# Convolutional attention, image normalisation, token attention and a top-two expert layer

A Trainium2 kernel in raw Bass, and a series of changes to it. Each change is traced through the code, then its result is given.

The kernel runs four stages in turn: a convolutional attention, an image norm, a token attention and an expert layer that picks two of eight experts per token. Tokens are worked in `NCH` = 8 chunks of `CH` = 512, with the first and last trips mostly peeled around an engine loop. Many operands are split into a high and a low part, and `split_product` adds three matmuls to form one product. In `experts`, the tensor engine transposes the chunk's weights into `ps_t`, the scalar engine copies them to `weight_t[0:E, :]`, `low_weights(g)` on the vector engine (among the lines left out) waits for `wt_high` at `g + 1` and raises `wt_ready`, and `spread_weight` broadcasts each expert's row into one of `YR` = 2 banks. Within a stage, engines are ordered against each other only by counted semaphores, and `need` leaves out a wait whose count is a Python integer of zero or less.

## The inputs

The reference program's inputs, by name, type and shape:

~~~text
x: float32 [16, 128, 16, 16]
L0_conv_Wq: float32 [128, 128, 3, 3]
L0_conv_Wk: float32 [128, 128, 3, 3]
L0_conv_Wv: float32 [128, 128, 3, 3]
L0_conv_Wc: float32 [128, 128, 3, 3]
L0_conv_gamma: float32 [128]
L0_conv_beta: float32 [128]
L1_attn_wq_s: float32 [128, 128]
L1_attn_wk_s: float32 [128, 128]
L1_attn_wv_r: float32 [128, 32]
L1_attn_wq_r: float32 [128, 128]
L1_attn_wk_ret: float32 [16, 16]
L1_attn_w_out: float32 [128, 128]
L1_ffn_Wg: float32 [128, 8]
L1_ffn_W1: float32 [8, 128, 512]
L1_ffn_W2: float32 [8, 512, 128]
~~~

## The kernel

This version passes the check below. Parts that the changes do not touch are left out, as marked.

~~~python
from contextlib import ExitStack
import concourse.bass as bass
from concourse import mybir
F32 = mybir.dt.float32
F32R = mybir.dt.float32r
I32 = mybir.dt.int32
U32 = mybir.dt.uint32
ALU = mybir.AluOpType
ACT = mybir.ActivationFunctionType
AX = mybir.AxisListType
P = 128
NI, HW = 16, 16
PIX = HW * HW
TOK = NI * PIX
PAD = HW + 2
CH = 512
NCH = TOK // CH
G = CH // P
TAPS = [(dy, dx) for dy in range(3) for dx in range(3)]
NEG = -1.0e30
EPS = 1e-5
def f32(ap):
    return ap.bitcast(F32)
def need(eng, semaphore, count):
    if not isinstance(count, int) or count > 0:
        eng.wait_ge(semaphore, count)
def split_product(pe, out, w_h, w_l, x_h, x_l, start, stop):
    pe.matmul(out, w_h, x_h, start=start, stop=False)
    pe.matmul(out, w_h, x_l, start=False, stop=False)
    return pe.matmul(out, w_l, x_h, start=False, stop=stop)
def conv_attention(nc, sb, sem, bank, pad_h, pad_l, resid, virt, ident, wc_h, wc_l, x_chwn, x_cnhw,
                   w_qkv, w_c):
    scale = float(P) ** -0.5
    with ExitStack() as ctx:
# ... lines 35 to 79 left out
        @block.sync
        def _(sp):
            sp.dma_start(w_raw[:, 0], w_qkv[:, 0]).then_inc(w_loaded[0], 16)
            for i in range(4):
                sp.dma_start(x_raw[:, 4 * i:4 * i + 4], x_chwn[:, 4 * i:4 * i + 4]).then_inc(x_loaded[i], 16)
                if i == 0:
                    sp.dma_start(w_raw[:, 1], w_qkv[:, 1]).then_inc(w_loaded[1], 16)
                if i == 1:
                    sp.dma_start(w_raw[:, 2], w_qkv[:, 2]).then_inc(w_loaded[2], 16)
            sp.dma_start(w_raw[:, 3], w_c).then_inc(w_loaded[3], 16)
            sp.dma_start(resid[:, :], x_cnhw).then_inc(late_loaded, 16)
            sp.wait_ge(late_loaded, 16)
        @block.gpsimd
        def _(pool):
            for grid in (grid_h, grid_l):
                pool.memset(f32(grid[:, 0:PAD:PAD - 1, :]), 0.0).then_inc(border_zeroed, 1)
                columns = grid[:, 1:PAD - 1, :].rearrange("p h (c n) -> p h c n", n=NI)
                pool.memset(f32(columns[:, :, 0:PAD:PAD - 1, :]), 0.0).then_inc(border_zeroed, 1)
            pool.memset(ident[:, :], 0.0).then_inc(ident_zeroed, 1)
            pool.memset(mask[:, :], 0.0).then_inc(mask_steps, 1)
            pool.wait_ge(ident_zeroed, 1)
            pool.affine_select(out=ident[:, :], in_=ident[:, :], compare_op=ALU.not_equal, fill=1.0, base=0,
                               pattern=[[-1, P]], channel_multiplier=1).then_inc(ident_ready, 1)
            blocks = mask[:, :].rearrange("p (b n) -> p b n", n=NI)
            pool.wait_ge(mask_steps, 1)
            pool.affine_select(out=blocks, in_=blocks, compare_op=ALU.is_ge, fill=NEG, base=0,
                               pattern=[[-NI, P // NI], [0, NI]], channel_multiplier=1).then_inc(mask_steps, 1)
            pool.wait_ge(mask_steps, 2)
            pool.affine_select(out=blocks, in_=blocks, compare_op=ALU.is_ge, fill=NEG, base=NI - 1,
                               pattern=[[NI, P // NI], [0, NI]], channel_multiplier=-1).then_inc(mask_steps, 1)
        def rows(grid, i):
            return grid[:, 2 * i + 1:2 * i + 3, NI:NI + HW * NI]
        @block.scalar
        def _(act):
            def weight_high(n):
                act.wait_ge(w_loaded[n], 16)
                dst = w_h[:, n] if n < 3 else wc_h[:, :, :]
                nc.scalar.activation(dst, w_raw[:, n], ACT.Copy).then_inc(w_high, 1)
            def x_half(i):
                act.wait_ge(x_loaded[i // 2], 16)
                nc.scalar.activation(rows(grid_h, i), x_raw[:, 2 * i:2 * i + 2], ACT.Copy).then_inc(x_high, 1)
            weight_high(0)
            x_half(0)
            x_half(1)
            weight_high(1)
            x_half(2)
            weight_high(2)
            for i in range(3, NCH):
                x_half(i)
            weight_high(3)
            def copies(c, j):
                act.wait_ge(conv_done[j], c + 1)
                need(act, a_scores, c)
                need(act, v_turned, c)
                nc.scalar.activation(qkv[:, j, :], ps_conv[j][:, :], ACT.Copy).then_inc(conv_copied[j], 1)
            def exponent(c):
                act.wait_ge(shifted, c + 1)
                need(act, probs_ready, c)
                nc.scalar.activation(expd[:, :, :], scores[:, :, :], ACT.Exp, scale=scale).then_inc(a_exp, 1)
            def turn_probs(c):
                act.wait_ge(probs_turned, c + 1)
                need(act, a_out, c)
                nc.scalar.activation(probs_t[:, :, :], ps_pt[:, :].rearrange("p (g n) -> p g n", g=G),
                                     ACT.Copy).then_inc(probs_t_ready, 1)
            for j in range(3):
                copies(0, j)
            def step(c):
                exponent(c)
                copies(c + 1, 0)
                copies(c + 1, 1)
                turn_probs(c)
                copies(c + 1, 2)
            step(0)
            with act.Fori(1, NCH - 1) as c:
                step(c)
            exponent(NCH - 1)
            turn_probs(NCH - 1)
        @block.vector
        def _(dve):
            def weight_low(n):
                dve.wait_ge(w_high, n + 1)
                high, low = (w_h[:, n], w_l[:, n]) if n < 3 else (wc_h[:, :, :], wc_l[:, :, :])
                nc.vector.tensor_tensor(low, w_raw[:, n], f32(high), ALU.subtract).then_inc(w_ready, 1)
            def x_low(i, count=1):
# ... lines 164 to 177 left out
            def turn_v(c):
                dve.wait_ge(v_turned, c + 1)
                need(dve, a_out, c)
                nc.vector.tensor_copy(v_tok[:, :, :], ps_vt[:, :].rearrange("p (g n) -> p g n", g=G)
                                      ).then_inc(v_tok_ready, 1)
            def softmax(c):
                dve.wait_ge(a_scores, c + 1)
                need(dve, a_exp, c)
                nc.vector.tensor_tensor(scores[:, :, :], ps_s[:, :].rearrange("p (g n) -> p g n", g=G),
                                        mask[:, :].unsqueeze(1).broadcast_to([P, G, P]), ALU.add
                                        ).then_inc(masked, 1)
                dve.wait_ge(masked, c + 1)
                nc.vector.tensor_reduce(row_max[:, :], scores[:, :, :], AX.X, ALU.max).then_inc(maxed, 1)
                dve.wait_ge(maxed, c + 1)
                nc.vector.tensor_tensor(scores[:, :, :], scores[:, :, :],
                                        row_max[:, :].unsqueeze(2).broadcast_to([P, G, P]), ALU.subtract
                                        ).then_inc(shifted, 1)
                turn_v(c)
                dve.wait_ge(a_exp, c + 1)
                nc.vector.tensor_reduce(row_sum[:, :], expd[:, :, :], AX.X, ALU.add).then_inc(summed, 1)
                dve.wait_ge(summed, c + 1)
                nc.vector.reciprocal(row_inv[:, :], row_sum[:, :]).then_inc(inverted, 1)
                dve.wait_ge(inverted, c + 1)
                need(dve, probs_turned, c)
                nc.vector.tensor_tensor(probs[:, :, :], expd[:, :, :],
                                        row_inv[:, :].unsqueeze(2).broadcast_to([P, G, P]), ALU.mult
                                        ).then_inc(probs_ready, 1)
            def store_virt(c):
                dve.wait_ge(a_out, c + 1)
                dst = virt[:, :, bass.ds(2 * c, 2), :]
                nc.vector.tensor_copy(dst, ps_o[:, :].rearrange("p (h w n) -> p n h w", h=2, w=HW)
                                      ).then_inc(virt_ready, 1)
            softmax(0)
            store_virt(0)
            with dve.Fori(1, NCH) as c:
                softmax(c)
                store_virt(c)
        @block.tensor
        def _(pe):
            def convolve(c, j):
                pe.wait_ge(x_ready, c + 2)
                need(pe, conv_copied[j], c)
                for t, (dy, dx) in enumerate(TAPS):
                    span = slice(dx * NI, (dx + HW) * NI)
                    last = split_product(pe, ps_conv[j][:, :], w_h[:, j, t, :], w_l[:, j, t, :],
                                         grid_h[:, bass.ds(2 * c + dy, 2), span],
                                         grid_l[:, bass.ds(2 * c + dy, 2), span], t == 0, t == 8)
                last.then_inc(conv_done[j], 1)
            def score(c):
                for j in range(3):
                    pe.wait_ge(conv_copied[j], c + 1)
                need(pe, masked, c)
                for g in range(G):
                    part = slice(g * P, (g + 1) * P)
                    last = pe.matmul(ps_s[:, part], qkv[:, 0, part], qkv[:, 1, part], start=True, stop=True)
                last.then_inc(a_scores, 1)
                need(pe, v_tok_ready, c)
                for g in range(G):
                    part = slice(g * P, (g + 1) * P)
                    last = pe.transpose(ps_vt[:, part], qkv[:, 2, part], ident[:, :])
                last.then_inc(v_turned, 1)
            def turn(c):
                pe.wait_ge(probs_ready, c + 1)
                need(pe, probs_t_ready, c)
                for g in range(G):
                    last = pe.transpose(ps_pt[:, g * P:(g + 1) * P], probs[:, g, :], ident[:, :])
                last.then_inc(probs_turned, 1)
            def attend(c):
                pe.wait_ge(probs_t_ready, c + 1)
                pe.wait_ge(v_tok_ready, c + 1)
                need(pe, virt_ready, c)
                for g in range(G):
                    last = pe.matmul(ps_o[:, g * P:(g + 1) * P], v_tok[:, g, :], probs_t[:, g, :],
                                     start=True, stop=True)
                last.then_inc(a_out, 1)
            pe.wait_ge(border_zeroed, 4)
            pe.wait_ge(ident_ready, 1)
            for j in range(3):
                pe.wait_ge(w_ready, j + 1)
                convolve(0, j)
            def step(c):
                score(c)
                convolve(c + 1, 0)
                turn(c)
                convolve(c + 1, 1)
                attend(c)
                convolve(c + 1, 2)
            step(0)
            with pe.Fori(1, NCH - 1) as c:
                step(c)
            score(NCH - 1)
            turn(NCH - 1)
            attend(NCH - 1)
def image_norm(nc, sb, sem, bank, pad_h, pad_l, virt, gamma, beta, ones, norm_a, norm_b):
    with ExitStack() as ctx:
        stats = sb("stats", [P, NI, 6], where=ctx)
        chan = sb("chan", [P, NI, 2], where=ctx)
# ... lines 275 to 288 left out
        rstd_done = sem("rstd_done")
        block = ctx.enter_context(nc.Block())
        @block.sync
        def _(sp):
            sp.dma_start(gb[:, 0:1], gamma).then_inc(gb_loaded, 16)
            sp.dma_start(gb[:, 1:2], beta).then_inc(gb_loaded, 16)
        @block.gpsimd
        def _(pool):
            pool.memset(power[:, :], -0.5).then_inc(b_consts, 1)
            pool.memset(ones[:, :], 1.0 / P).then_inc(b_consts, 1)
            for pad in (pad_h, pad_l):
                grid = pad[:, :].rearrange("p (n h w) -> p n h w", n=NI, h=PAD)
                pool.memset(f32(grid[:, :, 0:PAD:PAD - 1, :]), 0.0).then_inc(border2_zeroed, 1)
                pool.memset(f32(grid[:, :, 1:PAD - 1, 0:PAD:PAD - 1]), 0.0).then_inc(border2_zeroed, 1)
            pool.wait_ge(b_consts, 2)
            pool.wait_ge(b_steps, 4)
            pool.tensor_tensor(norm_a[:, :], var[:, :], power[:, :], ALU.pow).then_inc(rstd_done, 1)
        @block.vector
        def _(dve):
            for n in range(NI):
                nc.vector.bn_stats(stats[:, n, :], virt[:, n].rearrange("p h w -> p (h w)")).then_inc(stats_done, 1)
            dve.wait_ge(stats_done, NI)
            for n in range(NI):
                nc.vector.bn_aggr(chan[:, n, :], stats[:, n, :]).then_inc(chan_done, 1)
            dve.wait_ge(mean_summed, 1)
            nc.vector.tensor_copy(mu[:, :], bank[0][:, 0:NI]).then_inc(b_steps, 1)
            dve.wait_ge(b_steps, 1)
            nc.vector.tensor_tensor(off[:, :], chan[:, :, 0], mu[:, :], ALU.subtract).then_inc(b_steps, 1)
            dve.wait_ge(b_steps, 2)
            nc.vector.tensor_tensor(spread[:, :], off[:, :], off[:, :], ALU.mult).then_inc(b_steps, 1)
            dve.wait_ge(b_steps, 3)
            nc.vector.tensor_tensor(off[:, :], spread[:, :], chan[:, :, 1], ALU.add).then_inc(var_summed, 1)
            dve.wait_ge(var_summed, 2)
            nc.vector.tensor_scalar(var[:, :], bank[1][:, 0:NI], EPS, None, ALU.add).then_inc(b_steps, 1)
            dve.wait_ge(rstd_done, 1)
            dve.wait_ge(gb_loaded, 32)
            nc.vector.tensor_scalar(norm_a[:, :], norm_a[:, :], gb[:, 0:1], None, ALU.mult).then_inc(b_steps, 1)
            dve.wait_ge(b_steps, 5)
            nc.vector.tensor_tensor(off[:, :], mu[:, :], norm_a[:, :], ALU.mult).then_inc(b_steps, 1)
            dve.wait_ge(b_steps, 6)
            nc.vector.tensor_scalar(norm_b[:, :], off[:, :], -1.0, gb[:, 1:2], ALU.mult, ALU.add).then_inc(b_steps, 1)
        @block.tensor
        def _(pe):
            pe.wait_ge(b_consts, 2)
            pe.wait_ge(chan_done, NI)
            pe.matmul(bank[0][:, 0:NI], ones[:, :], chan[:, :, 0], start=True, stop=True).then_inc(mean_summed, 1)
            pe.wait_ge(var_summed, 1)
            pe.matmul(bank[1][:, 0:NI], ones[:, :], off[:, :], start=True, stop=True).then_inc(var_summed, 1)
def token_attention(nc, sb, sem, bank, pad_h, pad_l, resid, virt, z2_h, z2_l, logits, ident, wc_h, wc_l, norm_a,
                    norm_b, d_wqs, d_wks, d_wvr, d_wqrT, d_wkretT, d_wout, d_wg):
    S, D = 8, 16
    NP = S // 2
    NR = 160
    RV = 34
    RVW = 96
    with ExitStack() as ctx:
# ... lines 345 to 446 left out
        WLOADS = 6
        STACK = 16 * (3 * NP + 3 * S)
        RS, LS = 10, 3
        block = ctx.enter_context(nc.Block())
        def chunk(tensor, g):
            return tensor[:, bass.ds(g * CH, CH)]
        @block.sync
        def _(sp):
            for dst, src in ((wq, d_wqs), (wk, d_wks), (wvr, d_wvr), (wqr_t, d_wqrT), (wout, d_wout), (wg, d_wg)):
                sp.dma_start(dst[:, :], src).then_inc(a_loaded, 16)
            sp.wait_ge(blocks_zeroed, 1)
            for s in range(S):
                at = slice(s * D, (s + 1) * D)
                sp.dma_start(ret_blocks[at, at], d_wkretT).then_inc(blocks_loaded, 16)
            def stack(g, b):
                tok = slice(b * PIX, (b + 1) * PIX)
                if b == 0:
                    sp.wait_ge(q_ready, g + 1)
                else:
                    need(sp, st_done, 2 * S * g)
                for p in range(NP):
                    for slot, part in enumerate((q_h, q_l, q_h)):
                        sp.dma_start(f32(q_stack[32 * slot:32 * slot + 32, p, tok]), f32(part[32 * p:32 * p + 32, tok])
                                     ).then_inc(stacked[b], 16)
                if b == 0:
                    sp.wait_ge(k_ready, g + 1)
                for s in range(S):
                    for slot, part in enumerate((k_h, k_h, k_l)):
                        row = 32 * slot + D * (s % 2)
                        sp.dma_start(f32(k_stack[row:row + D, s, tok]), f32(part[D * s:D * s + D, tok])
                                     ).then_inc(stacked[b], 16)
            def move_max(g, b):
                sp.wait_ge(m_ready, 2 * g + b + 1)
                for p in range(NP):
                    sp.dma_start(f32(q_stack[96:100, p, b * PIX:(b + 1) * PIX]), f32(m_rows[4 * p:4 * p + 4, :])
                                 ).then_inc(m_moved, 16)
            def body(g, last=False):
                move_max(g, 0)
                move_max(g, 1)
                if not last:
                    stack(g + 1, 0)
                    stack(g + 1, 1)
            sp.wait_ge(stack_init, NP + 1)
            stack(0, 0)
            stack(0, 1)
            body(0)
            with sp.Fori(1, NCH - 1) as g:
                body(g)
            body(NCH - 1, last=True)
        @block.gpsimd
        def _(pool):
            pool.memset(ret_blocks[:, :], 0.0).then_inc(blocks_zeroed, 1)
            pool.memset(power[:, :], -0.5).then_inc(c_consts, 1)
            pool.memset(rvx[:, :, 2 * D:RVW], 1.0).then_inc(c_consts, 1)
            pool.memset(f32(k_stack[:, :, :]), 0.0).then_inc(stack_init, 1)
            pool.wait_ge(blocks_zeroed, 1)
            pool.wait_ge(c_consts, 2)
            pool.wait_ge(stack_init, 1)
            pool.memset(one_rows[96:100], 1.0).then_inc(ones_steps, 1)
            pool.wait_ge(ones_steps, 1)
            pool.affine_select(out=one_rows[96:100], in_=one_rows[96:100], compare_op=ALU.is_ge, fill=0.0, base=0,
                               pattern=[[-2, 2], [0, CH]], channel_multiplier=1).then_inc(ones_steps, 1)
            pool.wait_ge(ones_steps, 2)
            pool.affine_select(out=one_rows[96:100], in_=one_rows[96:100], compare_op=ALU.is_ge, fill=0.0, base=1,
                               pattern=[[2, 2], [0, CH]], channel_multiplier=-1).then_inc(ones_steps, 1)
            pool.wait_ge(ones_steps, 3)
            for p in range(NP):
                pool.tensor_copy(k_stack[96:100, 2 * p:2 * p + 2, :], one_rows[96:100]).then_inc(stack_init, 1)
                pool.wait_ge(stack_init, p + 2)
            def rstd(n):
                pool.wait_ge(ln_steps, LS * n + 3)
                pool.tensor_tensor(ln_rstd[:, :], ln_var[:, :], power[:, :], ALU.pow).then_inc(ln_power, 1)
            rstd(0)
            rstd(1)
            with pool.Fori(2, 2 * NCH) as n:
                rstd(n)
        @block.scalar
        def _(act):
            def normalise(n):
                nc.scalar.activation(virt[:, n], virt[:, n], ACT.Relu, scale=norm_a[:, n:n + 1],
                                     bias=norm_b[:, n:n + 1]).then_inc(y_done, 1)
            def high(n):
                act.wait_ge(y_done, n + 1)
                nc.scalar.activation(img_h[:, n, 1:1 + HW, 1:1 + HW], virt[:, n], ACT.Copy).then_inc(y_high, 1)
            for n in range(NI):
                normalise(n)
                if n % 2:
                    high(n - 1)
                    high(n)
            act.wait_ge(a_loaded, 16 * WLOADS)
            nc.scalar.activation(wq_h[:, :], wq[:, :], ACT.Copy, scale=float(D) ** -0.5).then_inc(wa_high, 1)
            nc.scalar.activation(wk_h[:, :], wk[:, :], ACT.Copy).then_inc(wa_high, 1)
            def keep_t(g):
                act.wait_ge(t_ready, g + 1)
                nc.scalar.activation(chunk(resid, g), t_chunk[:, :], ACT.Copy).then_inc(t_kept, 1)
            def split_zt(g):
                act.wait_ge(z_turned, g + 1)
# ... lines 544 to 546 left out
            def split_qk(g):
                if not (isinstance(g, int) and g == 0):
                    for b in range(2):
                        act.wait_ge(stacked[b], STACK * g)
# ... lines 551 to 554 left out
            def keep_tok(g, half):
                act.wait_ge(tok_done, 2 * g + half + 1)
                need(act, pv_done, 2 * S * g)
                src = (ps_x, ps_conv)[half][:, 0:2 * NR].rearrange("p (j f) -> p j f", j=2)
                two = slice(2 * half, 2 * half + 2)
                nc.scalar.activation(r_query[:, g, two, :], src[:, :, 0:P], ACT.Copy).then_inc(tok_copied, 1)
                nc.scalar.activation(rvx[:, two, 0:2 * D], src[:, :, P:NR], ACT.Copy).then_inc(tok_copied, 1)
            def exponent(g, b, s):
                act.wait_ge(st_done, 2 * S * g + S * b + s + 1)
# ... lines 564 to 577 left out
            def keep_t2(g):
                act.wait_ge(t2_ready, g + 1)
                nc.scalar.activation(chunk(resid, g), t2_chunk[:, :], ACT.Copy).then_inc(t2_kept, 1)
            def split_z2(g):
                act.wait_ge(z2_turned, g + 1)
                nc.scalar.activation(z2_f[:, :], ps_x[:, :], ACT.Copy).then_inc(z2_steps, 1)
                act.wait_ge(z2_steps, 2 * g + 1)
                nc.scalar.activation(chunk(z2_h, g), z2_f[:, :], ACT.Copy).then_inc(z2_steps, 1)
            def body(g, first=False, last=False):
                if not first:
                    gate(g - 1, 1)
                if not last:
                    keep_t(g + 1)
                for s in range(S):
                    exponent(g, 0, s)
                    if not first:
                        if s == 0:
                            keep_o(g - 1)
                        if s == 2:
                            keep_t2(g - 1)
                        if s == 5:
                            split_z2(g - 1)
                keep_ret(g, 0, 0)
                keep_ret(g, 0, 1)
                for s in range(S):
                    exponent(g, 1, s)
                    if s == 1:
                        gate(g, 0)
                    if not last and s == 2:
                        split_zt(g + 1)
                    if not last and s == 4:
                        split_qk(g + 1)
                    if s == 5:
                        keep_ret(g, 1, 0)
                keep_ret(g, 1, 1)
                if not last:
                    keep_tok(g + 1, 0)
                    keep_tok(g + 1, 1)
# ... lines 616 to 630 left out
        def _(dve):
# ... lines 632 to 650 left out
            def add_conv(g):
                dve.wait_ge(conv_done, g + 1)
                need(dve, t_kept, g)
                need(dve, t_turned, g)
                nc.vector.tensor_tensor(t_chunk[:, :], ps_conv[:, :], chunk(resid, g), ALU.add).then_inc(t_ready, 1)
            def layer_norm(n, turned, count, dst):
                dve.wait_ge(turned, count)
# ... lines 658 to 721 left out
            def add_attention(g):
                dve.wait_ge(out_done, g + 1)
                nc.vector.tensor_tensor(t2_chunk[:, :], ps_x[:, :], chunk(resid, g), ALU.add).then_inc(t2_ready, 1)
            def low_z2(g):
                dve.wait_ge(z2_steps, 2 * g + 2)
# ... lines 727 to 732 left out
            def body(g, first=False, last=False):
                for s in range(S):
                    row_max(g, 0, s)
                    if s == 3 and not first:
                        retrieve(g - 1, 1)
                split_max(g, 0)
                for s in range(S):
                    row_max(g, 1, s)
                    if s == 0 and not last:
                        add_conv(g + 1)
                    if not first:
                        if s == 1:
                            add_attention(g - 1)
                        if s == 3:
                            layer_norm(2 * g, t2_turned, g, z2_tok)
                        if s == 6:
                            low_z2(g - 1)
                        if s == 7:
                            keep_logits(g - 1)
                split_max(g, 1)
                if not last:
                    layer_norm(1 if first else 2 * g + 1, t_turned, g + 2, z_tok)
                retrieve(g, 0)
                if not last:
                    low_zt(g + 1)
                    low_qk(g + 1)
# ... lines 759 to 772 left out
        def _(pe):
            def conv_taps(g, taps):
# ... lines 775 to 782 left out
                if taps[-1] == 8:
                    last.then_inc(conv_done, 1)
            def turn(dst, src, signal):
                for j in range(G):
                    last = pe.transpose(dst[:, j * P:(j + 1) * P], src[:, j * P:(j + 1) * P], ident[:, :])
# ... lines 788 to 849 left out
            def tail_turn(g):
                pe.wait_ge(ret_steps, RS * (2 * g + 2))
                pe.wait_ge(m_ready, 2 * g + 3 if not (isinstance(g, int) and g == NCH - 1) else 2 * NCH)
                turn(ps_x, flat(o_tok), o_turned)
            def tail_out(g):
# ... lines 855 to 868 left out
            def body(g, first=False, last=False):
                for s in range(S):
                    scores(g, 0, s)
                    if not last:
                        conv_taps(g + 1, range(s, s + 1) if s < 7 else range(7, 9))
                turn_max(g, 0, tok_copied, 4 * g + 2)
                for s in range(S):
                    shifted_scores(g, 0, s)
                    scores(g, 1, s)
                    if s:
                        retrieve(g, 0, s - 1)
                    if not first:
                        if s == 0:
                            tail_turn(g - 1)
                        if s == 1:
                            tail_out(g - 1)
                        if s == 2:
                            tail_turn2(g - 1)
                        if s == 5:
                            tail_turn_back(g - 1, 2 * g + 1)
                        if s == 6:
                            tail_route(g - 1)
                retrieve(g, 0, S - 1)
                turn_max(g, 1, *((m_ready, 1) if first else (logits_kept, g)))
                if not last:
                    pe.wait_ge(m_ready, 2 * g + 2)
                    head_turn(g + 1)
                for s in range(S):
                    shifted_scores(g, 1, s)
                    if s:
                        retrieve(g, 1, s - 1)
                    if not last and s == 2:
                        head_turn_back(g + 1, 2 if first else 2 * g + 2)
                    if not last and s == 4:
                        head_project(g + 1)
                retrieve(g, 1, S - 1)
                if not last:
                    head_tokens(g + 1)
# ... lines 907 to 925 left out
def experts(nc, sb, sem, bank, resid, z2_h, z2_l, logits, ident, f_w1, f_w2, out):
    E, FB = 8, 4
    NK = E * FB
    NT = NCH * G
    HR, YR = 4, 2
    with ExitStack() as ctx:
# ... lines 932 to 971 left out
        stored = [sem("stored0"), sem("stored1")]
        ps_h, ps_w, ps_y, ps_t = bank[0:HR], bank[HR:HR + YR], bank[6], bank[7]
        block = ctx.enter_context(nc.Block())
        @block.sync
        def _(sp):
            for e in range(E):
                sp.dma_start(w1[:, e], f_w1[:, e]).then_inc(w1_loaded[e], 16)
                sp.dma_start(w2[:, e], f_w2[:, e]).then_inc(w2_loaded[e], 16)
            for g in range(NCH):
                sp.wait_ge(out_ready, g + 1)
                sp.dma_start(out[:, g * CH:(g + 1) * CH], out_sb[:, g % 2, :]).then_inc(stored[g % 2], 16)
            for half in stored:
                sp.wait_ge(half, 16 * NCH // 2)
        @block.gpsimd
        def _(pool):
            pool.iota(rank_i[:, :], [[-1, E]], base=E, channel_multiplier=0).then_inc(rank_made, 1)
            pool.memset(f32(weight_t[:, :]), 0.0).then_inc(rows_zeroed, 1)
            pool.memset(sel_f[:, :, :], 0.0).then_inc(sel_steps, 1)
            for n, base in enumerate((0, -32)):
                pool.wait_ge(sel_steps, n + 1)
                pool.affine_select(out=sel_f[:, :, :], in_=sel_f[:, :, :], compare_op=ALU.not_equal, fill=1.0,
                                   base=base, pattern=[[-1, E], [0, P]], channel_multiplier=1).then_inc(sel_steps, 1)
            pool.wait_ge(sel_steps, 3)
            pool.tensor_copy(sel[:, :, :], sel_f[:, :, :]).then_inc(sel_steps, 1)
        @block.scalar
        def _(act):
            for e in range(E):
                act.wait_ge(w1_loaded[e], 16)
                nc.scalar.activation(w1_h[:, e], w1[:, e], ACT.Copy).then_inc(w1_high, 1)
            act.wait_ge(choice, 12)
            nc.scalar.activation(share[:, 1, :], gap[:, :], ACT.Exp).then_inc(share_exp, 1)
            def stage_weights(g):
                need(act, wt_turned, g)
                nc.scalar.activation(weight_chunk[:, :, :], weight[:, bass.ds(g * G, G), :], ACT.Copy
                                     ).then_inc(wt_staged, 1)
            def high_weights(g):
                act.wait_ge(wt_turned, g + 1)
                need(act, spread, E * g)
                nc.scalar.activation(weight_t[0:E, :], ps_t[0:E, :], ACT.Copy).then_inc(wt_high, 1)
            def silu(g, k):
                act.wait_ge(hidden, NK * g + k + 1)
                need(act, scaled_done, NK * g + k - 1)
                nc.scalar.activation(hid[:, k % 2], ps_h[k % HR][:, :], ACT.Silu).then_inc(silu_done, 1)
            def body(g, last=False):
                for k in range(NK):
                    silu(g, k)
                    if k == NK // 4 and not last:
                        stage_weights(g + 1)
                    if k == NK - 5 and not last:
                        high_weights(g + 1)
            act.wait_ge(rows_zeroed, 1)
            act.wait_ge(weights_ready, 1)
            stage_weights(0)
            high_weights(0)
            body(0)
            with act.Fori(1, NCH - 1) as g:
                body(g)
            body(NCH - 1, last=True)
        @block.vector
        def _(dve):
            wide = [P, NT, E]
            def step(ins, count):
                ins.then_inc(choice, 1)
                dve.wait_ge(choice, count)
            dve.wait_ge(rank_made, 1)
            step(nc.vector.tensor_copy(rank[:, :], rank_i[:, :]), 1)
            count = 1
            for n, src in ((0, logits), (1, other)):
                top, mark = best[:, n, :], hot[:, n]
                step(nc.vector.tensor_reduce(top, src[:, :, :], AX.X, ALU.max), count + 1)
                step(nc.vector.tensor_tensor(mark, src[:, :, :], top.unsqueeze(2).broadcast_to(wide), ALU.is_equal),
                     count + 2)
                step(nc.vector.tensor_tensor(mark, mark, rank[:, :].unsqueeze(1).broadcast_to(wide), ALU.mult),
                     count + 3)
                step(nc.vector.tensor_reduce(first[:, :], mark, AX.X, ALU.max), count + 4)
                step(nc.vector.tensor_tensor(mark, mark, first[:, :].unsqueeze(2).broadcast_to(wide), ALU.is_equal),
                     count + 5)
                count += 5
                if n == 0:
                    nc.vector.scalar_tensor_tensor(other[:, :, :], mark, NEG, logits[:, :, :], ALU.mult, ALU.add
                                                   ).then_inc(rank_made, 1)
                    dve.wait_ge(rank_made, 2)
# ... lines 1054 to 1071 left out
            def scale(g, k):
                dve.wait_ge(silu_done, NK * g + k + 1)
                if k % FB == 0:
                    dve.wait_ge(spread, E * g + k // FB + 1)
                need(dve, down_done, NK * g + k - 1)
                nc.vector.tensor_tensor(scaled[:, k % 2], hid[:, k % 2], ps_w[k // FB % YR][:, :], ALU.mult
                                        ).then_inc(scaled_done, 1)
            def finish(g, slot, turn):
                dve.wait_ge(down_done, NK * g + NK)
                need(dve, stored[slot], 16 * turn)
                nc.vector.tensor_tensor(out_sb[:, slot], ps_y[:, :], resid[:, bass.ds(g * CH, CH)], ALU.add
                                        ).then_inc(out_ready, 1)
            def body(g, slot, turn, last=False):
                for k in range(NK):
                    scale(g, k)
                    if k == NK - 4 and not last:
                        low_weights(g + 1)
                finish(g, slot, turn)
            low_weights(0)
            body(0, 0, 0)
            body(1, 1, 0)
            with dve.Fori(1, NCH // 2 - 1) as pair:
                body(2 * pair, 0, pair)
                body(2 * pair + 1, 1, pair)
            body(NCH - 2, 0, NCH // 2 - 1)
            body(NCH - 1, 1, NCH // 2 - 1, last=True)
        @block.tensor
        def _(pe):
            def turn_weights(g):
                pe.wait_ge(wt_staged, g + 1)
                need(pe, wt_ready, g)
                for j in range(G):
                    last = pe.transpose(ps_t[0:E, j * P:(j + 1) * P], weight_chunk[:, j, :], ident[:, :])
                last.then_inc(wt_turned, 1)
            def spread_weight(g, e):
                if e == 0:
                    pe.wait_ge(wt_ready, g + 1)
                need(pe, scaled_done, NK * g + FB * (e - 1))
                pe.matmul(ps_w[e % YR][:, :], sel[:, e, :], weight_t[:, :], start=True, stop=True
                          ).then_inc(spread, 1)
            def up(g, k):
                e, f = k // FB, k % FB
                if isinstance(g, int) and g == 0 and f == 0:
                    pe.wait_ge(w1_ready, e + 1)
                need(pe, silu_done, NK * g + k - HR + 1)
                at = (slice(None), bass.ds(g * CH, CH))
                w = slice(f * P, (f + 1) * P)
                split_product(pe, ps_h[k % HR][:, :], w1_h[:, e, w], w1_l[:, e, w], z2_h[at], z2_l[at], True, True
                              ).then_inc(hidden, 1)
            def down(g, k):
                e, f = k // FB, k % FB
                if isinstance(g, int) and g == 0 and f == 0:
                    pe.wait_ge(w2_loaded[e], 16)
                if k == 0:
                    need(pe, out_ready, g)
                pe.wait_ge(scaled_done, NK * g + k + 1)
                pe.matmul(ps_y[:, :], w2[:, e, f, :], scaled[:, k % 2], start=(k == 0), stop=(k == NK - 1)
                          ).then_inc(down_done, 1)
            LEAD = 3
            def body(g, last=False):
                for k in range(NK):
                    if k + LEAD < NK:
                        if (k + LEAD) % FB == 0:
                            spread_weight(g, (k + LEAD) // FB)
                        up(g, k + LEAD)
                    elif not last:
                        if k + LEAD == NK:
                            spread_weight(g + 1, 0)
                        up(g + 1, k + LEAD - NK)
                    down(g, k)
                    if k == NK // 2 and not last:
                        turn_weights(g + 1)
            for k in range(LEAD):
                up(0, k)
            pe.wait_ge(sel_steps, 4)
            pe.wait_ge(weights_ready, 1)
            turn_weights(0)
            spread_weight(0, 0)
            body(0)
            with pe.Fori(1, NCH - 1) as g:
                body(g)
            body(NCH - 1, last=True)
def mixed_kernel(nc, x_chwn, x_cnhw, w_qkv, w_c, gamma, beta, wqs, wks, wvr, wqrT, wkretT, wout, wg, f_w1, f_w2, out):
    with ExitStack() as ctx:
        def sb(name, shape, dt=F32, where=ctx):
            return where.enter_context(nc.sbuf_tensor(name, shape, dt))
        def sem(name):
            return ctx.enter_context(nc.semaphore(name))
        bank = [ctx.enter_context(nc.psum_tensor(f"bank{i}", [P, CH], F32)) for i in range(8)]
        resid = sb("resid", [P, TOK])
        wc_h = sb("wc_h", [P, 9, P], F32R)
        wc_l = sb("wc_l", [P, 9, P], F32R)
        ident = sb("ident", [P, P])
        ones = sb("ones", [P, P])
        norm_a = sb("norm_a", [P, NI])
        norm_b = sb("norm_b", [P, NI])
        pad_h = sb("pad_h", [P, PAD * PAD * NI], F32R)
        pad_l = sb("pad_l", [P, PAD * PAD * NI], F32R)
        virt = sb("virt", [P, NI, HW, HW])
        conv_attention(nc, sb, sem, bank, pad_h, pad_l, resid, virt, ident, wc_h, wc_l, x_chwn, x_cnhw,
                       w_qkv, w_c)
        image_norm(nc, sb, sem, bank, pad_h, pad_l, virt, gamma, beta, ones, norm_a, norm_b)
        z2_h = sb("z2_h", [P, TOK], F32R)
        z2_l = sb("z2_l", [P, TOK], F32R)
        logits = sb("logits", [P, NCH * G, 8])
        token_attention(nc, sb, sem, bank, pad_h, pad_l, resid, virt, z2_h, z2_l, logits, ident, wc_h, wc_l, norm_a,
                        norm_b, wqs, wks, wvr, wqrT, wkretT, wout, wg)
        experts(nc, sb, sem, bank, resid, z2_h, z2_l, logits, ident, f_w1, f_w2, out)
_INS = ["x_chwn", "x_cnhw", "w_qkv", "w_c", "gamma", "beta", "wqs", "wks", "wvr", "wqrT", "wkretT", "wout", "wg",
        "w1", "w2"]
def kernel(x, L0_conv_Wq, L0_conv_Wk, L0_conv_Wv, L0_conv_Wc, L0_conv_gamma, L0_conv_beta, L1_attn_wq_s,
           L1_attn_wk_s, L1_attn_wv_r, L1_attn_wq_r, L1_attn_wk_ret, L1_attn_w_out, L1_ffn_Wg, L1_ffn_W1, L1_ffn_W2):
    import numpy as np
    import concourse.bacc as bacc
    from concourse.bass_utils import run_bass_kernel_spmd
    def taps(w):
        return np.asarray(w).transpose(1, 2, 3, 0).reshape(P, 9, P)
    x, w1, w2 = np.asarray(x), np.asarray(L1_ffn_W1), np.asarray(L1_ffn_W2)
    laid = [
        x.transpose(1, 2, 3, 0).reshape(P, HW, HW * NI), x.transpose(1, 0, 2, 3).reshape(P, TOK),
        np.stack([taps(w) for w in (L0_conv_Wq, L0_conv_Wk, L0_conv_Wv)], axis=1), taps(L0_conv_Wc),
        np.asarray(L0_conv_gamma).reshape(P, 1), np.asarray(L0_conv_beta).reshape(P, 1),
        np.asarray(L1_attn_wq_s), np.asarray(L1_attn_wk_s), np.asarray(L1_attn_wv_r),
        np.asarray(L1_attn_wq_r).T, np.asarray(L1_attn_wk_ret).T, np.asarray(L1_attn_w_out),
        np.asarray(L1_ffn_Wg), w1.transpose(1, 0, 2), w2.reshape(8, G, P, P).transpose(2, 0, 1, 3),
    ]
    nc = bacc.Bacc("TRN2", target_bir_lowering=False, num_devices=1)
    arrays, args = {}, []
    for name, a in zip(_INS, laid):
        arrays[f"in_{name}"] = np.ascontiguousarray(a)
        args.append(nc.dram_tensor(f"in_{name}", a.shape, mybir.dt.from_np(a.dtype), kind="ExternalInput").ap())
    args.append(nc.dram_tensor("out", (P, TOK), F32, kind="ExternalOutput").ap())
    mixed_kernel(nc, *args)
    r = run_bass_kernel_spmd(nc, [arrays], core_ids=[0])
    return np.ascontiguousarray(r.results[0]["out"].reshape(P, NI, HW, HW).transpose(1, 0, 2, 3))
~~~

## The check

Each version is built for the chip and then run in the instruction-level simulator with its race detector on. The run must end, and the outputs must be finite and agree with the reference within bounds. A version can fail by a data race (a PSUM bank conflict among them), a semaphore race, a deadlock, NaN or inf, wrong values, a read of memory that it has not written, or a refusal by the build. The simulator fills memory that was never written with NaN and refuses most reads of bytes that still belong to an earlier tile.

## Change 1, to the kernel above

This one passes the check and is taken as given; later changes start from it.

~~~diff
--- before.py
+++ after.py
@@ -1151,6 +1151,7 @@
             with pe.Fori(1, NCH - 1) as g:
                 body(g)
             body(NCH - 1, last=True)
+DEBUG = ""
 def mixed_kernel(nc, x_chwn, x_cnhw, w_qkv, w_c, gamma, beta, wqs, wks, wvr, wqrT, wkretT, wout, wg, f_w1, f_w2, out):
     with ExitStack() as ctx:
         def sb(name, shape, dt=F32, where=ctx):
@@ -1176,7 +1177,16 @@
         logits = sb("logits", [P, NCH * G, 8])
         token_attention(nc, sb, sem, bank, pad_h, pad_l, resid, virt, z2_h, z2_l, logits, ident, wc_h, wc_l, norm_a,
                         norm_b, wqs, wks, wvr, wqrT, wkretT, wout, wg)
-        experts(nc, sb, sem, bank, resid, z2_h, z2_l, logits, ident, f_w1, f_w2, out)
+        if not DEBUG:
+            experts(nc, sb, sem, bank, resid, z2_h, z2_l, logits, ident, f_w1, f_w2, out)
+        else:
+            src = resid[:, :] if DEBUG == "resid" else f32(z2_h[:, :])
+            s = sem("dbg")
+            with nc.Block() as block:
+                @block.sync
+                def _(sp):
+                    sp.dma_start(out, src).then_inc(s, 16)
+                    sp.wait_ge(s, 16)
 _INS = ["x_chwn", "x_cnhw", "w_qkv", "w_c", "gamma", "beta", "wqs", "wks", "wvr", "wqrT", "wkretT", "wout", "wg",
         "w1", "w2"]
 def kernel(x, L0_conv_Wq, L0_conv_Wk, L0_conv_Wv, L0_conv_Wc, L0_conv_gamma, L0_conv_beta, L1_attn_wq_s,
~~~

## Change 2, on top of change 1

~~~diff
--- before.py
+++ after.py
@@ -1013,6 +1013,7 @@
                 need(act, scaled_done, NK * g + k - 1)
                 nc.scalar.activation(hid[:, k % 2], ps_h[k % HR][:, :], ACT.Silu).then_inc(silu_done, 1)
             def body(g, last=False):
+                high_weights(g)
                 for k in range(NK):
                     silu(g, k)
                     if k == NK // 4 and not last:
~~~

The change adds a call `high_weights(g)` at the head of `body` in the scalar block of `experts`, and keeps the existing calls before `body(0)` and at `k == NK - 5`. Two things are to be checked: whether every write of `weight_t[0:E, :]` is ordered against `low_weights` and the matmuls of `spread_weight`, and whether the count of `wt_high` stands for the chunk that `low_weights` waits for.

In the scalar block the call `high_weights(0)` stands right before `body(0)`, and the new head of `body` issues `high_weights(0)` again. Both activations read `ps_t[0:E, :]` and write `weight_t[0:E, :]`. The second waits for `wt_turned` 1, which the first already had, and `need(act, spread, E * g)` with count 0 emits nothing. Neither waits on `wt_high`, which the first raises on completion. The Trainium skill's page "ScalarE: Activation LUTs" states that back-to-back ACTIVATEs overlap, so issue order alone does not finish the first write. The two writes of the same rows are unordered, which is a data race.

The bytes agree: `turn_weights(1)` needs `wt_staged` 2, and `stage_weights(1)` comes only at `k == NK // 4`. Between these two writes it is the ordering rule that breaks.

The second fault is the count: `wt_high` stands at 2 with only chunk 0 copied. `low_weights(1)` comes at `k == NK - 4`, long after this pair, which issues before `silu(0, 0)`.

Verdict: it fails with a data race.

Result: the version failed with a data race.

~~~text
RaceCondition: Single-core race (core 0)
WRITE(weight_t) without proper synchronization with prior op WRITE(weight_t) which is Activation instruction #377, but this WRITE is only synchronized with Activation instructions through #376.
Prior Instruction I-3203 : ACT Activation wait:S[wt_turned]>=1 out=[dt.float32r@weight_t_set:[[512, 8], [1, 512]]] in=[dt.float32@bank7_set:[[512, 8], [1, 512]], 0, 1, 0] func=ActivationFunctionType.Copy  update:S[wt_high]++1
Current Instruction I-3205 : ACT Activation wait:S[wt_turned]>=1 out=[dt.float32r@weight_t_set:[[512, 8], [1, 512]]] in=[dt.float32@bank7_set:[[512, 8], [1, 512]], 0, 1, 0] func=ActivationFunctionType.Copy  update:S[wt_high]++1
~~~

## Change 3, on top of change 1

~~~diff
--- before.py
+++ after.py
@@ -1022,7 +1022,6 @@
             act.wait_ge(rows_zeroed, 1)
             act.wait_ge(weights_ready, 1)
             stage_weights(0)
-            high_weights(0)
             body(0)
             with act.Fori(1, NCH - 1) as g:
                 body(g)
~~~

The change removes the call `high_weights(0)` that stood between `stage_weights(0)` and `body(0)` in the scalar block of `experts`. Two things are to be checked: whether `silu(0, k)` can reach the call at `k == NK - 5` given its waits on `scaled_done`, and whether `wt_high` and `weight_t` still receive chunk 0's weights before `low_weights(0)` and `spread_weight(0, 0)` need them.

`silu(g, k)` asks for `scaled_done` at `NK * g + k - 1`. With g = 0, for k = 0 and 1 the counts are -1 and 0, so `need` emits nothing; `silu(0, 2)` waits for 1. The first increment comes from `scale(0, 0)` on the vector engine, whose stream runs `low_weights(0)` before `body(0, 0, 0)`. The call at `k == NK - 5` is k = 27, behind `silu(0, 2)`. The scalar engine reaches it only if the vector engine gets past `low_weights(0)`.

`stage_weights(0)` and `turn_weights(0)` still bring chunk 0 into `ps_t`. The activation that copies it into `weight_t[0:E, :]` and raises `wt_high` sits in `high_weights`, and the first remaining call is `high_weights(1)` at k = 27. Until then `wt_high` is 0, while `low_weights(0)` needs chunk 0's count, 1.

The circle closes: the vector engine waits in `low_weights(0)` for `wt_high` 1, which the scalar engine would give after `silu(0, 27)`; the scalar engine waits at `silu(0, 2)` for `scaled_done` 1, which `scale(0, 0)` would give after `low_weights(0)`. Neither moves, so the kernel deadlocks.

Verdict: it deadlocks.

Result: the version deadlocked.

~~~text
DeadlockException: Deadlock detected!
simulate(): machine quiescent with 15 timeline(s) still parked — deadlock:
  Core 0: DVE waits for ACT, ACT waits for DVE.
  The program has branches, so an instruction said to be still to come may never run.
  Core 0: DVE is stuck at I-3644 (TensorTensor, kernel.py:1069): wt_high (Sem228) is 0 and must be >= 1. ACT I-3288 (Activation, kernel.py:1010) would add 1, but comes 53 instructions after I-3208, where ACT is stuck; 1 more instruction would add to it.
  Core 0: ACT is stuck at I-3208 (Activation, kernel.py:1014): scaled_done (Sem233) is 0 and must be >= 1. DVE I-3647 (TensorTensor, kernel.py:1076) would add 1, but comes 2 instructions after I-3644, where DVE is stuck; 191 more instructions would add to it.
[cut]
~~~

## Change 4, on top of change 1

~~~diff
--- before.py
+++ after.py
@@ -207,16 +207,14 @@
                 dst = virt[:, :, bass.ds(2 * c, 2), :]
                 nc.vector.tensor_copy(dst, ps_o[:, :].rearrange("p (h w n) -> p n h w", h=2, w=HW)
                                       ).then_inc(virt_ready, 1)
-            softmax(0)
-            store_virt(0)
-            with dve.Fori(1, NCH) as c:
+            with dve.Fori(0, NCH) as c:
                 softmax(c)
                 store_virt(c)
         @block.tensor
         def _(pe):
             def convolve(c, j):
                 pe.wait_ge(x_ready, c + 2)
-                need(pe, conv_copied[j], c)
+                pe.wait_ge(conv_copied[j], c)
                 for t, (dy, dx) in enumerate(TAPS):
                     span = slice(dx * NI, (dx + HW) * NI)
                     last = split_product(pe, ps_conv[j][:, :], w_h[:, j, t, :], w_l[:, j, t, :],
@@ -226,12 +224,12 @@
             def score(c):
                 for j in range(3):
                     pe.wait_ge(conv_copied[j], c + 1)
-                need(pe, masked, c)
+                pe.wait_ge(masked, c)
                 for g in range(G):
                     part = slice(g * P, (g + 1) * P)
                     last = pe.matmul(ps_s[:, part], qkv[:, 0, part], qkv[:, 1, part], start=True, stop=True)
                 last.then_inc(a_scores, 1)
-                need(pe, v_tok_ready, c)
+                pe.wait_ge(v_tok_ready, c)
                 for g in range(G):
                     part = slice(g * P, (g + 1) * P)
                     last = pe.transpose(ps_vt[:, part], qkv[:, 2, part], ident[:, :])
~~~

The change folds `softmax(0)` and `store_virt(0)` into `dve.Fori(0, NCH)`, and replaces three `need` calls in `convolve` and `score` with plain `pe.wait_ge`. Two things are to be checked: whether a wait for count 0, immediate or from a loop register, is accepted and passes at once, and whether the loop's first iteration gives the same waits, increments and `virt` slice as the peeled calls.

On the tensor engine the three replaced lines differ from `need` only where the count is the integer 0. That is `convolve(0, j)` for three values of j, and `score(0)` for `masked` and `v_tok_ready`: five new waits. On the vector engine c is now a loop register, so `need` emits its waits for `a_exp`, `a_out` and `probs_turned` with value 0 on the first trip: three more. Each asks that a semaphore be at least 0, which holds before any increment, so all eight pass at once and hold nothing back.

The peeled calls plus `dve.Fori(1, NCH)` made 1 + 7 = 8 trips; `dve.Fori(0, NCH)` makes 8. With c = 0 the waits on `a_scores`, `masked`, `maxed`, `v_turned`, `a_exp`, `summed`, `inverted` and `a_out` come to `c + 1` = 1, as in the peeled calls. The `then_inc` lines are the same, so each semaphore rises by 1 per trip. `bass.ds(2 * c, 2)` starts at row 0 on the first trip and at row 14 on the last, covering the 16 rows of `virt` once.

Verdict: it passes the check.

Result: the version passed the check.
